# A change to a kernel

A Trainium2 kernel in raw Bass. Each change is traced through the code before it is run; then its result is given, and at the end why.

## The inputs

From the reference program:

~~~python
kernel_name = 'mk_adaln_ffn_d2_seqx_r8_380e8b'
~~~

The reference program's inputs, by name, type and shape:

~~~text
x: float32 [128, 32, 512]
cond_128: float32 [128, 128]
fside_S_0: float32 [32]
L0_cond_W0: float32 [128, 128]
L0_cond_b0: float32 [128]
L0_cond_W1: float32 [128, 128]
L0_cond_b1: float32 [128]
L0_cond_W2: float32 [128, 8]
L0_cond_b2: float32 [8]
L0_cond_weight: float32 [8, 32, 32, 1]
L0_cond_bias_k: float32 [8, 32]
L0_ffn_W_base: float32 [512, 512]
L0_ffn_b_base: float32 [512]
L0_ffn_lora_A: float32 [16, 8, 512]
L0_ffn_lora_B: float32 [16, 512, 8]
L0_ffn_router_W: float32 [16, 512]
L0_ffn_router_b: float32 [16]
L0_ffn_domain_prior: float32 [16]
L0_ffn_active: int32 [4]
L1_cond_weight: float32 [32, 8, 9]
L1_cond_c_weight: float32 [32, 128]
L1_ffn_base_W: float32 [512, 512]
L1_ffn_gate_W: float32 [28, 512]
L1_ffn_lora_A: float32 [28, 8, 512]
L1_ffn_lora_B: float32 [28, 512, 8]
~~~

## The kernel

This version passes the check below. Parts that the changes do not touch are left out, as marked.

~~~python
import numpy as np
import concourse.bass as bass
from concourse import mybir
from contextlib import ExitStack
P = 128
BATCH, CH, D = 128, 32, 512
BT = P // CH
NT = BATCH // BT
HC = D // P
NPH, NQ = 4, D // 4
GROUPS, GC, TAPS = 4, 8, 9
CG = BT * GROUPS
WIN = 12
KIM = WIN * GC
KC = KIM + BT
NQP = NQ + 2
E0, ACT0, R = 16, 4, 8
L0N = ACT0 * R
ZS = R + 1
Z0N = ACT0 * ZS
E1 = 28
L1N = E1 * R
H1N = L1N + E1
HB = L1N // 2
K1 = HB
K0 = 3 * L0N + 5
MK = 8
UA = 3
PHASED_OUT = True
SCALING = 2.0
EPS = 1e-12
UNROLL, LAG = 4, 2
C_COND, C_W0, C_W1, C_W2, C_B2, C_B0, C_B1, C_FS, C_CW = 0, 128, 256, 384, 392, 400, 401, 402, 434
C_END = C_CW + CH
class Tile:
    def __init__(self, i, c):
        self.i, self.c = i, c
    def __add__(self, n):
        return Tile(self.i, self.c + n)
    def n(self):
        return self.c if self.i is None else self.i * UNROLL + self.c
    def mod(self, m):
        return self.c % m
    def over(self, m):
        return self.c // m if self.i is None else self.i * (UNROLL // m) + self.c // m
    def count(self, of=1, part=1):
        return self.c * of + part if self.i is None else self.i * (UNROLL * of) + (self.c * of + part)
    def live(self):
        return self.i is not None or 0 <= self.c < NT
def steps(engine, step, first, last, loop_from, loops):
    for c in range(first, loop_from):
        step(Tile(None, c))
    with engine.Fori(0, loops) as i:
        for u in range(UNROLL):
            step(Tile(i, loop_from + u))
    for c in range(loop_from + loops * UNROLL, last + 1):
        step(Tile(None, c))
def build(nc, x, xt, pack, kw, rows_a, rows_b, router, active, b_base, w0, w1, a1, b1, wc, out):
    f32, f32r, i32, u32 = mybir.dt.float32, mybir.dt.float32r, mybir.dt.int32, mybir.dt.uint32
    ALU = mybir.AluOpType
    ACT = mybir.ActivationFunctionType
    X = mybir.AxisListType.X
    ctx = ExitStack()
    with ctx:
        def sb(name, shape, dt=f32):
            return ctx.enter_context(nc.sbuf_tensor(name, shape, dt))
        def pb(name, banks=1):
            return ctx.enter_context(nc.psum_tensor(name, [P, banks * 512], f32))
        def sem(name):
            return ctx.enter_context(nc.semaphore(name))
        scratch = nc.dram_tensor("x1_scratch", (NT, P, NPH, NQP), f32, kind="Internal").ap()
# ... lines 72 to 74 left out
        b1_sb = sb("b1_sb", [K1, 2, D])
# ... lines 76 to 88 left out
        b0_stack = sb("b0_stack", [K0, D], f32r)
        b1_hi = sb("b1_hi", [K1, 2, D], f32r)
        b1_lo = sb("b1_lo", [K1, 2, D], f32r)
        mix = sb("mix", [P, NT, P])
        mix_raw = sb("mix_raw", [P, CH // BT * BATCH])
        ident = sb("ident", [P, P])
        ident_r = sb("ident_r", [P, P], f32r)
        ones = sb("ones", [P, P])
        ones_r = sb("ones_r", [P, P], f32r)
        a0 = sb("a0", [P, HC, Z0N])
        minus_lo_row = sb("minus_lo_row", [P, 1])
        iota_e_i = sb("iota_e_i", [P, E1], i32)
        iota_e = sb("iota_e", [P, E1])
        m1 = sb("m1", [P, BATCH])
        m2 = sb("m2", [P, BATCH])
        am = sb("am", [P, MK])
        am_max = sb("am_max", [P, 1])
        am_exp = sb("am_exp", [P, MK])
        am_sum = sb("am_sum", [P, 1])
        am_rec = sb("am_rec", [P, 1])
        att = sb("att", [P, MK])
        att_t = sb("att_t", [P, BATCH])
        beta0 = sb("beta0", [P, NT])
        beta1 = sb("beta1", [P, CH])
        beta1_rows = sb("beta1_rows", [KC, NT, CH])
        beta5 = sb("beta5", [P, NT, 5])
        rs0 = sb("rs0", [P, Z0N])
        prior = sb("prior", [1, E0])
        prior_log = sb("prior_log", [1, E0])
        vall = sb("vall", [1, E0])
        vact = sb("vact", [1, ACT0])
        vrow = sb("vrow", [P, ACT0])
        z_add = sb("z_add", [P, NT, Z0N])
        x_sb = sb("x_sb", [P, 4, D])
        xt_sb = sb("xt_sb", [P, 4, HC * P])
        xt_hi = sb("xt_hi", [P, 2, HC * P], f32r)
        xt_lo = sb("xt_lo", [P, 2, HC * P], f32r)
        u_hi = sb("u_hi", [P, 4, Z0N + D], f32r)
        u_lo = sb("u_lo", [P, 4, Z0N + D], f32r)
        mix_hi = sb("mix_hi", [P, 4, P], f32r)
        mix_lo = sb("mix_lo", [P, 4, P], f32r)
        z0 = sb("z0", [P, Z0N])
        z0_nmax = sb("z0_nmax", [P, 1])
        z0_exp = sb("z0_exp", [P, ACT0])
        z0_sum = sb("z0_sum", [P, 1])
        z0_rec = sb("z0_rec", [P, 1])
        alpha = sb("alpha", [P, ACT0])
        g0 = sb("g0", [P, L0N])
        g0s = sb("g0s", [P, K0], f32r)
# ... lines 138 to 142 left out
        c1_lo = sb("c1_lo", [P, 2, NPH, P], f32r)
        logits = sb("logits", [P, E1])
        top = sb("top", [P, 8])
        top_i = sb("top_i", [P, 8], u32)
# ... lines 147 to 164 left out
        NY = D // 2
        ZA, ZB, ZE = 512 - Z0N - NY, 512, 512 + NY
        HALVES = {"a": (slice(ZA, ZB), slice(0, Z0N + NY)), "b": (slice(ZB, ZE), slice(Z0N + NY, Z0N + D))}
        p_z0 = p_y0[:, ZA:ZA + Z0N]
# ... lines 169 to 185 left out
        beta1_mm, beta1_done, beta0_mm, beta0_done = sem("beta1_mm"), sem("beta1_done"), sem("beta0_mm"), sem("beta0_done")
        beta1_moved, wc_beta_done = sem("beta1_moved"), sem("wc_beta_done")
        mix_mm, mix_act_done, mix_dve_done = sem("mix_mm"), sem("mix_act_done"), sem("mix_dve_done")
        raw_act_done, mix_rest_done = sem("raw_act_done"), sem("mix_rest_done")
# ... lines 190 to 196 left out
        b1_hi_done, b1_lo_done = sem("b1_hi_done"), sem("b1_lo_done")
        zrow_mm, rs0_done, vlog_done, vall_done = sem("zrow_mm"), sem("rs0_done"), sem("vlog_done"), sem("vall_done")
        vrow_done, z_mul_done, z_add_done = sem("vrow_done"), sem("z_mul_done"), sem("z_add_done")
        beta5_ones, beta5_hi, beta5_lo, beta5_done = sem("beta5_ones"), sem("beta5_hi"), sem("beta5_lo"), sem("beta5_done")
# ... lines 201 to 206 left out
        z0_mm, z0_done, z0_nmax_done, z0_exp_done = sem("z0_mm"), sem("z0_done"), sem("z0_nmax_done"), sem("z0_exp_done")
        z0_rec_done, alpha_done, g0_done, g0_hi_done = sem("z0_rec_done"), sem("alpha_done"), sem("g0_done"), sem("g0_hi_done")
        g0_lo_done, g0_beta_done = sem("g0_lo_done"), sem("g0_beta_done")
# ... lines 210 to 220 left out
        def is_last(tile):
            return tile.i is None and tile.c == NT - 1
        def at(tile, c):
            return tile.i is None and tile.c == c
        def y1_bank(tile):
            return p_u[:, 0:512] if is_last(tile) else p_y1
        def after(eng, semaphore, tile, ahead=0, of=1, part=1):
            t = tile + ahead
            if t.live():
                eng.wait_ge(semaphore, t.count(of, part))
        def after_dma(eng, semaphores, tile, ahead=0, count=16):
            t = tile + ahead
            if t.live():
                m = len(semaphores)
                eng.wait_ge(semaphores[t.mod(m)], (t.over(m) + 1) * count)
        p_mlp, p_vrow = p_y0[:, 512:512 + P], p_y0[:, 680:680 + ACT0]
        p_am, p_att, p_beta0 = p_t[:, 0:MK], p_t[0:MK, P:2 * P], p_t[:, 2 * P:2 * P + NT]
        p_beta1 = p_cv[:, 0:CH]
        p_rs0, p_rsw0 = p_cv[:, 0:Z0N], {"a": p_cv[:, Z0N:Z0N + NY], "b": p_t[:, 0:NY]}
        def by_phases(a):
            return a[:].rearrange("p (a r o) -> p a r o", r=NPH, o=GC)
        def by_group(a):
            return a.rearrange("p r (a o) -> p a r o", o=GC)
        def mix_blocks(tiles, n, b):
            rows = slice(b * CH, (b + 1) * CH)
            return (mix[rows, tiles, b * CH + n:(b + 1) * CH:BT],
                    p_mix[n * CH:(n + 1) * CH, :].rearrange("p (m t b) -> p t b m", b=BT, t=NT)[:, tiles, b])
        RAW = CH // BT * BATCH // 2
        def raw_blocks(n, b):
            rows = slice(b * CH, (b + 1) * CH)
            return (mix[rows, REST, b * CH + n:(b + 1) * CH:BT],
                    mix_raw[n * CH:(n + 1) * CH, :].rearrange("p (m t b) -> p t b m", b=BT, t=NT)[:, REST, b])
        def by_slot(z):
            return z.rearrange("p (s n) -> p s n", n=ZS)
        FIRST, REST = slice(0, UNROLL), slice(UNROLL, NT)
        W0_ORDER = (0, 2, 1, 3)
        MIX_FIRST, MIX_REST = BT * BT // 2, BT * BT
        @block.sync
        def _(sp):
            def load_w0(c):
                sp.dma_start(w_sb[:, c, :], w0[:, c * D:(c + 1) * D]).then_inc(ld_w0[c], 16)
            def load_xt(t):
                sp.dma_start(xt_sb[:, t % 4, :], xt[t]).then_inc(xt_loaded[t % 4], 16)
# ... lines 264 to 284 left out
            load_xt(3)
            sp.wait_ge(ld_rows_b, 16 * ACT0)
            for n in range(1, 3):
                sp.dma_start(b0_raw[n * L0N:(n + 1) * L0N], b0_raw[0:L0N]).then_inc(copied_b, 16)
# ... lines 289 to 296 left out
            b1_v = b1.rearrange("p (a d) -> p a d", a=2)
            sp.dma_start(b1_sb[:], b1_v).then_inc(ld_b1, 16)
            def step(s):
                if (s + -1).live():
                    v = s + -1
                    after_dma(sp, x1_stored, v)
                    after(sp, cv_mm, v, -2)
                    for j in range(WIN // NPH):
                        rows = slice(j * NPH * GC, (j + 1) * NPH * GC)
                        sp.dma_start(win[rows, v.mod(2)], windows[v.n()][:, :, j:j + NQ]).then_inc(win_loaded[v.mod(2)], 16)
                if (s + 2).live():
                    after(sp, x1_done, s, -2)
                    sp.dma_start(x_sb[:, (s + 2).mod(4), :], x_v[(s + 2).n()]).then_inc(x_loaded[(s + 2).mod(4)], 16)
                if (s + 5).live():
                    t = s + 5
                    after(sp, xt_lo_done, t, -4)
                    sp.dma_start(xt_sb[:, t.mod(4), :], xt[t.n()]).then_inc(xt_loaded[t.mod(4)], 16)
                if (s + -3).live():
                    v = s + -3
                    after(sp, y_done, v)
                    sp.dma_start(out_v[v.n()], y_sb[:, v.mod(2), :]).then_inc(y_stored[v.mod(2)], 16)
                if s.live():
                    after(sp, x1_done, s)
                    sp.dma_start(scratch[s.n()], x1[:, s.mod(4)]).then_inc(x1_stored[s.mod(4)], 16)
            steps(sp, step, 0, NT + 2, 3, 6)
            for n in range(2):
                sp.wait_ge(y_stored[n], 16 * NT // 2)
        @block.gpsimd
        def _(pool):
# ... lines 326 to 343 left out
            def zero_mix(groups):
                for n in groups:
                    pool.memset(mix[:, n * UNROLL:(n + 1) * UNROLL, :], 0.0).then_inc(mix_zeroed, 1)
            zero_mix(range(0, 3))
            pool.wait_ge(ld_act, 16)
            experts = [pool.value_load(act_sb[0:1, k:k + 1], min_val=0, max_val=E0 - 1) for k in range(ACT0)]
            pool.wait_ge(ld_rows_a, 16)
            for k in range(ACT0):
                pool.tensor_copy(a0[:, :, k * ZS:(k + 1) * ZS], rows_sb[:, :, bass.ds(experts[k], 1), :].rearrange("p c e n -> p c (e n)")
                                 ).then_inc(a0_done, 1)
            pool.wait_ge(vlog_done, 1)
            pool.tensor_tensor(vall[:], prior_log[:], rt_sb[:, 0], ALU.add).then_inc(vall_done, 1)
            pool.wait_ge(vall_done, 1)
            for k in range(ACT0):
                pool.tensor_copy(vact[:, k:k + 1], vall[:, bass.ds(experts[k], 1)]).then_inc(vact_done, 1)
            zero_mix(range(3, NT // UNROLL))
            def step(s):
                if s.live():
                    if at(s, 0):
                        pool.wait_ge(beta5_done, 1)
                    after(pool, wc_beta_done, s, -1)
                    after(pool, g0_tr, s, -1)
                    pool.tensor_copy(g0s[:, 3 * L0N:K0], beta5[:, s.n(), :]).then_inc(g0_beta_done, 1)
                    if at(s, 1):
                        pool.wait_ge(raw_act_done, 2)
                        pool.wait_ge(mix_zeroed, NT // UNROLL)
                    if at(s, 1) or at(s, 2):
                        pool.wait_ge(g0_beta_done, s.c + 1)
                        for n in range(2 * s.c - 2, 2 * s.c):
                            for b in range(BT):
                                pool.tensor_copy(*raw_blocks(n, b)).then_inc(mix_rest_done, 1)
                                pool.wait_ge(mix_rest_done, n * BT + b + 1)
                if s.live():
                    if at(s, 0):
                        pool.wait_ge(beta1_moved, 16 * BT)
                    if at(s, 1) or at(s, 2):
                        pool.wait_ge(mix_rest_done, MIX_REST // 2 * s.c)
                    after(pool, g0_beta_done, s)
                    after(pool, cv_mm, s, -2)
                    pool.tensor_copy(wc_sb[KIM:KC, s.mod(2)].rearrange("b g (r o) -> b g r o", r=NPH),
                                     beta1_rows[KIM:KC, s.n(), :].rearrange("b (g o) -> b g o", g=GROUPS).unsqueeze(2)
                                     .to_broadcast([BT, GROUPS, NPH, GC])).then_inc(wc_beta_done, 1)
                if at(s, 1):
                    pool.wait_ge(b1_hi_done, 1)
                    pool.wait_ge(wc_beta_done, 2)
                    pool.tensor_tensor(b1_lo[:], b1_sb[:], b1_hi[:].bitcast(f32), ALU.subtract).then_inc(b1_lo_done, 1)
                    pool.wait_ge(b1_lo_done, 1)
            steps(pool, step, 0, NT + 1, 3, 6)
        @block.scalar
        def _(act):
            act.dma_start(rt_sb[:], router.rearrange("p (a e) -> p a e", a=2)).then_inc(ld_rt, 16)
            def xt_high(t):
                after_dma(act, xt_loaded, t)
                after(act, u_mm["a"], t, -2)
                after(act, u_mm["b"], t, -2)
                nc.scalar.copy(xt_hi[:, t.mod(2)], xt_sb[:, t.mod(4)]).then_inc(xt_hi_done, 1)
            def mix_high(t):
                if t.i is None and t.c in (0, UNROLL):
                    if t.c == 0:
                        act.wait_ge(mix_act_done, MIX_FIRST)
                        act.wait_ge(mix_dve_done, MIX_FIRST)
                    else:
                        act.wait_ge(mix_rest_done, MIX_REST)
                after(act, mixed_mm, t, -4)
                nc.scalar.copy(mix_hi[:, t.mod(4)], mix[:, t.n(), :]).then_inc(mixt_hi_done, 1)
            def u_high(t, half):
                banks, cols = HALVES[half]
                after(act, u_mm[half], t)
                after(act, mixed_mm, t, -4)
                nc.scalar.copy(u_hi[:, t.mod(4), cols], p_u[:, banks]).then_inc(u_hi_done[half], 1)
            def mix_copies(tiles, ns):
                for n in ns:
                    for b in range(BT):
                        nc.scalar.copy(*mix_blocks(tiles, n, b)).then_inc(mix_act_done, 1)
            def w0_high(c):
                act.wait_ge(ld_w0[c], 16)
                nc.scalar.copy(w0_hi[:, c, Z0N:Z0N + D], w_sb[:, c]).then_inc(w0_hi_act, 1)
            act.wait_ge(eps_done, 1)
            nc.scalar.activation(prior_log[:], prior[:], ACT.Ln).then_inc(vlog_done, 1)
# ... lines 423 to 431 left out
            xt_high(second)
            act.wait_ge(a0_done, ACT0)
            nc.scalar.copy(w0_hi[:, :, 0:Z0N], a0[:]).then_inc(a0_hi_done, 1)
            act.wait_ge(ident_done, 1)
            nc.scalar.copy(win[KIM:KC, 1].rearrange("k (b g) q -> k b (g q)", g=GROUPS),
                           ident[KIM:KC, KIM:KC].unsqueeze(2).to_broadcast([BT, BT, GROUPS * NQ])).then_inc(batch_rows_done, 1)
            u_high(first, "b")
            act.wait_ge(mix_zeroed, 1)
# ... lines 440 to 443 left out
            act.wait_ge(rsw0_mm, 1)
            nc.scalar.copy(b0_raw[3 * L0N:3 * L0N + 3, NY:D], p_rsw0["b"][3 * L0N:3 * L0N + 3]).then_inc(rsw0b_done, 1)
            xt_high(third)
            u_high(second, "b")
            act.wait_ge(rs0_done, 1)
            nc.scalar.copy(b0_raw[3 * L0N:3 * L0N + 3, 0:NY], p_rsw0["a"][3 * L0N:3 * L0N + 3]).then_inc(rsw0_done, 1)
            act.wait_ge(rsw0_done, 1)
            act.wait_ge(rsw0b_done, 1)
            act.wait_ge(ld_rows_b, 16 * ACT0)
            act.wait_ge(copied_b, 16 * 4)
            nc.scalar.copy(b0_round[:], b0_raw[:]).then_inc(b0_round_done, 1)
            mix_high(second)
            def step(s):
# ... lines 457 to 459 left out
                def c1_high(v):
                    after(act, c1_tr, v)
                    after(act, y1_mm, v, -2)
                    nc.scalar.copy(by_group(c1_hi[:, v.mod(2)]), by_phases(c1)).then_inc(c1_hi_done, 1)
                def z0_exponent(v):
                    after(act, z0_nmax_done, v)
                    nc.scalar.activation(z0_exp[:], by_slot(z0[:])[:, :, R], ACT.Exp, bias=z0_nmax[:],
                                         accum_out=z0_sum[:]).then_inc(z0_exp_done, 1)
                def g0t_copied(v):
                    after(act, g0_tr, v)
                    nc.scalar.copy(g0t[:], p_g0t).then_inc(g0t_done, 1)
                def t_exponent(v):
                    after(act, ntop_done, v)
                    nc.scalar.activation(t_exp[:], top[:, 0:2], ACT.Exp, bias=ntop[:],
                                         accum_out=t_sum[:]).then_inc(t_exp_done, 1)
                def w1_high(n):
                    half = slice(n * HC // 2, (n + 1) * HC // 2)
                    act.wait_ge(ld_w1, 16)
                    nc.scalar.copy(w1_hi[:, half], w_sb[:, half]).then_inc(w1_hi_done, 1)
                def raw_copied(n):
                    half = slice(n * RAW, (n + 1) * RAW)
                    nc.scalar.copy(mix_raw[:, half], p_mix[:, half]).then_inc(raw_act_done, 1)
# ... lines 482 to 505 left out
                elif at(s, 2):
                    u_high(s + 3, "b")
                    act.wait_ge(ld_b1, 16)
                    nc.scalar.copy(b1_hi[:], b1_sb[:]).then_inc(b1_hi_done, 1)
                    c1_high(s + -LAG)
                    u_high(s + 3, "a")
# ... lines 512 to 514 left out
                    g0t_copied(s)
                    act.wait_ge(mix_zeroed, NT // UNROLL)
                    mix_high(s + 2)
                else:
# ... lines 519 to 541 left out
        def _(dve):
            V = nc.vector
            V.memset(ones[:], 1.0).then_inc(ones_done, 1)
            dve.wait_ge(ones_done, 1)
            V.tensor_copy(ones_r[:], ones[:]).then_inc(ones_r_done, 1)
            V.memset(beta5[:, :, 3:5], 1.0).then_inc(beta5_ones, 1)
            dve.wait_ge(ld_rt, 16)
            V.tensor_scalar(prior[:], rt_sb[:, 1], EPS, None, ALU.add).then_inc(eps_done, 1)
            dve.wait_ge(ident_done, 1)
            V.tensor_copy(ident_r[:], ident[:]).then_inc(ident_r_done, 1)
            dve.wait_ge(iotas_done, 1)
            V.tensor_copy(iota_e[:], iota_e_i[:]).then_inc(iota_e_done, 1)
            V.tensor_copy(win[KIM:KC, 0].rearrange("k (b g) q -> k b (g q)", g=GROUPS),
                          ident[KIM:KC, KIM:KC].unsqueeze(2).to_broadcast([BT, BT, GROUPS * NQ])).then_inc(batch_rows_0, 1)
            def xt_low(t):
                after(dve, xt_hi_done, t)
                V.tensor_tensor(xt_lo[:, t.mod(2)], xt_sb[:, t.mod(4)], xt_hi[:, t.mod(2)].bitcast(f32),
                                ALU.subtract).then_inc(xt_lo_done, 1)
            first, second, third = (Tile(None, t) for t in range(3))
            def mix_low(t, wait=None):
                after(dve, mixt_hi_done, t)
                if wait is not None:
                    wait()
                V.tensor_tensor(mix_lo[:, t.mod(4)], mix[:, t.n(), :], mix_hi[:, t.mod(4)].bitcast(f32),
                                ALU.subtract).then_inc(mixt_lo_done, 1)
            def w0_high(c, n):
                dve.wait_ge(ld_w0[c], 16)
                V.tensor_copy(w0_hi[:, c, Z0N:Z0N + D], w_sb[:, c]).then_inc(w0_hi_dve, 1)
                dve.wait_ge(w0_hi_dve, n)
            def w0_low(c):
                V.tensor_tensor(w0_lo[:, c, Z0N:Z0N + D], w_sb[:, c], w0_hi[:, c, Z0N:Z0N + D].bitcast(f32),
                                ALU.subtract).then_inc(w0_lo_done, 1)
            def u_low(t, half):
                banks, cols = HALVES[half]
                after(dve, u_hi_done[half], t)
                V.tensor_tensor(u_lo[:, t.mod(4), cols], p_u[:, banks], u_hi[:, t.mod(4), cols].bitcast(f32),
                                ALU.subtract).then_inc(u_lo_done[half], 1)
            def mix_copies(tiles, ns):
                for n in ns:
                    for b in range(BT):
                        V.tensor_copy(*mix_blocks(tiles, n, b)).then_inc(mix_dve_done, 1)
            def w1_low(n):
                half = slice(n * HC // 2, (n + 1) * HC // 2)
                dve.wait_ge(w1_hi_done, n + 1)
                V.tensor_tensor(w1_lo[:, half], w_sb[:, half], w1_hi[:, half].bitcast(f32),
                                ALU.subtract).then_inc(w1_lo_done, 1)
            def z_rows(tiles, n):
                count = tiles.stop - tiles.start
                V.tensor_tensor(z_add[:, tiles], rs0[:].unsqueeze(1).to_broadcast([P, count, Z0N]),
                                beta0[:, tiles].unsqueeze(2).to_broadcast([P, count, Z0N]), ALU.mult).then_inc(z_mul_done, 1)
                dve.wait_ge(z_mul_done, n)
                logits = z_add[:, tiles].rearrange("p t (s n) -> p t s n", n=ZS)[:, :, :, R]
                V.tensor_tensor(logits, logits, vrow[:].unsqueeze(1).to_broadcast([P, count, ACT0]),
                                ALU.add).then_inc(z_add_done, 1)
            after_dma(dve, xt_loaded, first)
            V.tensor_copy(xt_hi[:, 0], xt_sb[:, 0]).then_inc(xt_hi_done, 1)
            dve.wait_ge(ld_pack, 16)
            w0_high(0, 1)
            w0_low(0)
            dve.wait_ge(am_mm, 1)
            V.tensor_tensor(am[:], p_am, pack_sb[:, C_B2:C_B2 + MK], ALU.add).then_inc(am_done, 1)
            dve.wait_ge(am_done, 1)
            V.tensor_reduce(am_max[:], am[:], X, ALU.max, negate=True).then_inc(am_max_done, 1)
            w0_high(2, 2)
            w0_low(2)
            xt_low(first)
            dve.wait_ge(beta1_mm, 1)
            V.tensor_tensor(beta1[:], p_beta1, pack_sb[:, C_FS:C_FS + CH], ALU.add).then_inc(beta1_done, 1)
            dve.wait_ge(am_exp_done, 1)
            V.reciprocal(am_rec[:], am_sum[:]).then_inc(am_rec_done, 1)
            dve.wait_ge(am_rec_done, 1)
            V.tensor_scalar(att[:], am_exp[:], am_rec[:], None, ALU.mult).then_inc(att_done, 1)
            dve.wait_ge(w0_hi_act, 1)
            w0_low(1)
            dve.wait_ge(att_t_mm, 1)
            dve.wait_ge(att_t_zeroed, 1)
            V.tensor_copy(att_t[0:MK], p_att).then_inc(att_t_done, 1)
            dve.wait_ge(w0_hi_act, 2)
            w0_low(3)
            dve.wait_ge(beta0_mm, 1)
            V.tensor_copy(beta0[:], p_beta0).then_inc(beta0_done, 1)
            dve.wait_ge(a0_hi_done, 1)
            V.tensor_tensor(w0_lo[:, :, 0:Z0N], a0[:], w0_hi[:, :, 0:Z0N].bitcast(f32), ALU.subtract).then_inc(a0_lo_done, 1)
            xt_low(second)
            u_low(first, "b")
            dve.wait_ge(mix_zeroed, 1)
            dve.wait_ge(mix_mm, 1)
            mix_copies(FIRST, range(BT // 2, BT))
            u_low(first, "a")
            mix_low(first)
            dve.wait_ge(vrow_mm, 1)
            V.tensor_copy(vrow[:], p_vrow).then_inc(vrow_done, 1)
            dve.wait_ge(zrow_mm, 1)
            V.tensor_copy(rs0[:], p_rs0).then_inc(rs0_done, 1)
            dve.wait_ge(rs0_done, 1)
            dve.wait_ge(vrow_done, 1)
            z_rows(FIRST, 1)
            dve.wait_ge(beta0_done, 1)
            V.tensor_copy(beta5[:, :, 0].bitcast(f32r), beta0[:]).then_inc(beta5_hi, 1)
            dve.wait_ge(beta5_hi, 1)
            V.tensor_tensor(beta5[:, :, 1], beta0[:], beta5[:, :, 0], ALU.subtract).then_inc(beta5_lo, 1)
            dve.wait_ge(beta5_lo, 1)
            dve.wait_ge(beta5_ones, 1)
            V.tensor_copy(beta5[:, :, 2], beta5[:, :, 0]).then_inc(beta5_done, 1)
            u_low(second, "b")
            def step(s):
                def output(v):
                    after(dve, y1_mm, v)
                    after_dma(dve, y_stored, v, -2)
                    V.tensor_tensor(y_sb[:, v.mod(2), :].rearrange("p (f q) -> p f q", f=NPH),
                                    y1_bank(v).rearrange("p (f q) -> p f q", f=NPH), x1[:, v.mod(4), :, 1:1 + NQ],
                                    ALU.add).then_inc(y_done, 1)
                def residual(v):
                    after(dve, y0_mm, v)
                    after_dma(dve, x_loaded, v)
                    after_dma(dve, x1_stored, v, -4)
                    V.tensor_tensor(x1[:, v.mod(4), :, 1:1 + NQ], p_x1.rearrange("p (f q) -> p f q", q=NQ),
                                    x_sb[:, v.mod(4), :].rearrange("p (f q) -> p f q", f=NPH), ALU.add).then_inc(x1_done, 1)
                def c1_transposed(v):
                    after(dve, cv_mm, v)
                    after(dve, c1_hi_done, v, -1)
                    after(dve, c1_lo_done, v, -1)
                    V.transpose(c1[:], p_cv).then_inc(c1_tr, 1)
                def c1_low(v):
                    after(dve, c1_hi_done, v)
                    V.tensor_tensor(by_group(c1_lo[:, v.mod(2)]), by_phases(c1),
                                    by_group(c1_hi[:, v.mod(2)].bitcast(f32)), ALU.subtract).then_inc(c1_lo_done, 1)
                def g1t_low(v):
                    after(dve, g1t_hi_done, v)
                    V.tensor_tensor(g1t_lo[:], p_g1t, g1t_hi[:].bitcast(f32), ALU.subtract).then_inc(g1t_lo_done, 1)
                def z0_logits(v):
                    after(dve, z0_mm, v)
                    if at(v, 0):
                        dve.wait_ge(z_add_done, 1)
                    V.tensor_tensor(z0[:], p_z0, z_add[:, v.n(), :], ALU.add).then_inc(z0_done, 1)
                    after(dve, z0_done, v)
                    V.tensor_reduce(z0_nmax[:], by_slot(z0[:])[:, :, R], X, ALU.max, negate=True).then_inc(z0_nmax_done, 1)
                def g0_scaled(v):
                    after(dve, z0_exp_done, v)
                    V.reciprocal(z0_rec[:], z0_sum[:]).then_inc(z0_rec_done, 1)
                    after(dve, z0_rec_done, v)
                    V.tensor_scalar(alpha[:], z0_exp[:], z0_rec[:], SCALING, ALU.mult, ALU.mult).then_inc(alpha_done, 1)
                    after(dve, alpha_done, v)
                    V.tensor_tensor(g0[:].rearrange("p (s r) -> p s r", r=R), by_slot(z0[:])[:, :, 0:R],
                                    alpha[:].unsqueeze(2).to_broadcast([P, ACT0, R]), ALU.mult).then_inc(g0_done, 1)
                    after(dve, g0_done, v)
                    after(dve, g0_tr, v, -1)
                    V.tensor_copy(g0s[:, 0:3 * L0N].rearrange("p (a n) -> p a n", n=L0N)[:, 0:3:2, :],
                                  g0[:].unsqueeze(1).to_broadcast([P, 2, L0N])).then_inc(g0_hi_done, 1)
                    after(dve, g0_hi_done, v)
                    V.tensor_tensor(g0s[:, L0N:2 * L0N], g0[:], g0s[:, 0:L0N].bitcast(f32), ALU.subtract).then_inc(g0_lo_done, 1)
                ahead = at(s, NT - 2) or is_last(s)
                early = at(s, 0) or at(s, 1)
                if at(s, 0):
                    z0_logits(s)
# ... lines 697 to 701 left out
                    V.scalar_tensor_tensor(b0_stack[:], b0_round[:].bitcast(f32), minus_lo_row[0:K0], b0_raw[:],
                                           ALU.mult, ALU.add).then_inc(b0_done, 1)
                    mix_low(s + 1)
                    u_low(s + 2, "b")
# ... lines 706 to 709 left out
                elif at(s, 1):
                    z0_logits(s)
                    u_low(s + 2, "b")
                    g0_scaled(s)
                    u_low(s + 2, "a")
                    mix_low(s + 1)
                    u_low(s + 3, "b")
                    xt_low(s + 4)
                    dve.wait_ge(a1_hi_done, 1)
                    V.tensor_tensor(a1_lo[:], a1_sb[:], a1_hi[:].bitcast(f32), ALU.subtract).then_inc(a1_lo_done, 1)
                    u_low(s + 3, "a")
                    w1_low(0)
                elif at(s, 2):
                    u_low(s + 3, "b")
                    residual(s + -1)
                    c1_transposed(s + -LAG)
                    w1_low(1)
                    c1_low(s + -LAG)
                    z0_logits(s)
                    u_low(s + 3, "a")
                    g0_scaled(s)
                    mix_low(s + 1)
                else:
                    if (s + -LAG).live() and not is_last(s + -LAG):
                        c1_transposed(s + -LAG)
                    if (s + -3).live() and not is_last(s + -LAG):
                        g1t_low(s + -3)
                    if s.live() and not is_last(s):
                        z0_logits(s)
                    if (s + -LAG).live() and not is_last(s + -LAG):
                        c1_low(s + -LAG)
                    if s.live() and not is_last(s):
                        g0_scaled(s)
                if is_last(s):
                    residual(s)
                if (s + -3).live() and not is_last(s + -LAG):
                    output(s + -3)
                if at(s, NT - 2):
                    residual(s)
                if not early and not at(s, 2) and (s + 4).live():
                    xt_low(s + 4)
                if (s + -LAG).live():
# ... lines 752 to 754 left out
                    after(dve, h1_mm, v)
                    V.tensor_copy(logits[:], p_h1[:, L1N:H1N]).then_inc(logits_done, 1)
                    if not at(s, 2) and (s + 2).live():
                        mix_low(s + 2, lambda: after(dve, logits_done, v))
                    else:
                        after(dve, logits_done, v)
                    V.max(top[:], logits[:]).then_inc(top_done, 1)
                    after(dve, top_done, v)
                    V.tensor_scalar(ntop[:], top[:, 0:1], -1.0, None, ALU.mult).then_inc(ntop_done, 1)
                    V.max_index(top_i[:], top[:], logits[:]).then_inc(top_i_done, 1)
                    after(dve, top_i_done, v)
                    V.tensor_copy(top_f[:], top_i[:, 0:2]).then_inc(top_f_done, 1)
# ... lines 767 to 772 left out
                    after(dve, t_rec_done, v)
                    V.tensor_scalar(prob[:], t_exp[:], t_rec[:], SCALING, ALU.mult, ALU.mult).then_inc(prob_done, 1)
                    after(dve, prob_done, v)
                    after(dve, top_f_done, v)
                    V.tensor_scalar(gate_a[:], iota_e[:], top_f[:, 0:1], prob[:, 0:1], ALU.is_equal, ALU.mult).then_inc(gate_a_done, 1)
                    V.tensor_scalar(gate_b[:], iota_e[:], top_f[:, 1:2], prob[:, 1:2], ALU.is_equal, ALU.mult).then_inc(gate_b_done, 1)
                    after(dve, gate_a_done, v)
                    after(dve, gate_b_done, v)
                    V.tensor_tensor(gate[:], gate_a[:], gate_b[:], ALU.add).then_inc(gate_done, 1)
                    after(dve, gate_done, v)
                    after(dve, g1_tr, v, -1)
                    V.tensor_tensor(g1[:].rearrange("p a (e r) -> p a e r", r=R),
                                    p_h1[:, 0:L1N].rearrange("p (a e r) -> p a e r", a=2, r=R),
                                    gate[:].rearrange("p (a e) -> p a e", a=2).unsqueeze(3).to_broadcast([P, 2, E1 // 2, R]),
                                    ALU.mult).then_inc(g1_done, 1)
                    if is_last(v + 1):
                        c1_low(v + 1)
                if is_last(s + -LAG):
                    output(s + -3)
                if at(s, NT - 2):
                    z0_logits(s + 1)
                    g0_scaled(s + 1)
                if not early and not at(s, 2) and (s + UA).live():
                    u_low(s + UA, "b")
                    u_low(s + UA, "a")
                if not early and not ahead and s.live():
                    residual(s)
                if at(s, 2):
                    xt_low(s + 4)
                    mix_low(s + 2)
                    z_rows(REST, 2)
                    dve.wait_ge(z_add_done, 2)
            dve.wait_ge(x1_padded, 2)
            steps(dve, step, 0, NT + 2, 3, 6)
        @block.tensor
        def _(pe):
            mm = nc.tensor.matmul
            def hi_passes(psum, operands, start):
                for n, (lhs_hi, _, rhs_hi, rhs_lo) in enumerate(operands):
                    mm(psum, lhs_hi, rhs_hi, start=start and n == 0, stop=False)
                    mm(psum, lhs_hi, rhs_lo, start=False, stop=False)
            def lo_passes(psum, operands, stop):
                for n, (_, lhs_lo, rhs_hi, _) in enumerate(operands):
                    last = mm(psum, lhs_lo, rhs_hi, start=False, stop=stop and n == len(operands) - 1)
                return last
            def column_sums(psum, rows, hi, lo):
                for c in range(HC):
                    mm(psum, ones_r[:, 0:rows], hi[:, c], start=c == 0, stop=False)
                    last = mm(psum, ones_r[:, 0:rows], lo[:, c], start=False, stop=c == HC - 1)
                return last
            def u_operands(t, cols):
                slot = t.mod(2)
                return [(xt_hi[:, slot, c * P:(c + 1) * P], xt_lo[:, slot, c * P:(c + 1) * P], w0_hi[:, c, cols], w0_lo[:, c, cols])
                        for c in range(HC)]
            def u_half(t, half):
                banks, cols = HALVES[half]
                after(pe, xt_hi_done, t)
                after(pe, u_lo_done[half], t, -1)
                hi_passes(p_u[:, banks], u_operands(t, cols), True)
                after(pe, xt_lo_done, t)
                lo_passes(p_u[:, banks], u_operands(t, cols), True).then_inc(u_mm[half], 1)
            pe.wait_ge(ones_done, 1)
            def keep_busy(n):
                for _ in range(n):
                    mm(p_u[:, 0:P], ones[:], ones[:], start=True, stop=True)
# ... lines 838 to 851 left out
            def first_chunk(n):
                c = W0_ORDER[n]
                pe.wait_ge(w0_lo_done, n + 1)
                hi_passes(p_u[:, banks], u_operands(first, cols)[c:c + 1], n == 0)
# ... lines 856 to 876 left out
            after(pe, xt_lo_done, first)
            lo_passes(p_u[:, banks], u_operands(first, cols), True).then_inc(u_mm["b"], 1)
            pe.wait_ge(beta0_done, 1)
            pe.wait_ge(ones_r_done, 1)
            column_sums(p_rsw0["b"], P, w0_hi[:, :, cols], w0_lo[:, :, cols]).then_inc(rsw0_mm, 1)
            pe.wait_ge(a0_lo_done, 1)
            u_half(first, "a")
            pe.wait_ge(vact_done, ACT0)
            mm(p_vrow, ones[0:1, :], vact[:], start=True, stop=True).then_inc(vrow_mm, 1)
            pe.wait_ge(beta1_done, 1)
            _, cols = HALVES["a"]
            column_sums(p_cv[:, 0:Z0N + NY], P, w0_hi[:, :, cols], w0_lo[:, :, cols]).then_inc(zrow_mm, 1)
            u_half(Tile(None, 1), "b")
            def step(s):
                def mixing(v):
                    slot = v.mod(4)
                    if at(v, 0):
                        pe.wait_ge(vrow_done, 1)
                    after(pe, u_lo_done["a"], v)
                    after(pe, u_lo_done["b"], v)
# ... lines 897 to 903 left out
                def transpose_g0(v):
                    after(pe, g0_lo_done, v)
                    after(pe, g0_beta_done, v)
                    if at(v, 0):
                        pe.wait_ge(beta0_done, 1)
                        pe.wait_ge(ident_r_done, 1)
                    mm(p_g0t, g0s[:], ident_r[:], start=True, stop=True).then_inc(g0_tr, 1)
                def low_rank_0(v):
                    after(pe, g0t_done, v)
                    if at(v, 0):
                        pe.wait_ge(b0_done, 1)
                    mm(p_y0[:, ZA + Z0N:ZB], g0t[:], b0_stack[:, 0:NY], start=False, stop=True, skip_group_check=True)
                    mm(p_y0[:, ZB:ZE], g0t[:], b0_stack[:, NY:D], start=False, stop=True).then_inc(y0_mm, 1)
                def conv(v):
                    after_dma(pe, win_loaded, v, 0, 16 * (WIN // NPH))
                    after(pe, c1_tr, v, -1)
                    after(pe, wc_beta_done, v)
                    if at(v, 0):
                        pe.wait_ge(ld_wc, 32)
                        pe.wait_ge(batch_rows_done, 1)
                        pe.wait_ge(batch_rows_0, 1)
                        pe.wait_ge(rsw0_done, 1)
                    for g in range(GROUPS):
                        for j in range(P // CH):
                            rows = slice(j * CH, (j + 1) * CH)
                            last = mm(p_cv[rows, :].rearrange("p (b g m) -> p b g m", b=BT, g=GROUPS)[:, :, g], wc_sb[:, v.mod(2), g, :],
                                      win[:, v.mod(2)].rearrange("p (b g) q -> p b g q", g=GROUPS)[:, :, g, rows],
                                      start=True, stop=True)
                    last.then_inc(cv_mm, 1)
                def transpose_g1(v):
                    after(pe, g1_done, v)
                    after(pe, g1t_lo_done, v, -1)
                    if at(v, 0):
                        pe.wait_ge(rsw0b_done, 1)
                    for a in range(2):
                        last = nc.tensor.transpose(p_g1t[:, a, :], g1[:, a, :], ident[:])
                    last.then_inc(g1_tr, 1)
                def low_rank_1(v, between=lambda: None):
                    ranks = [(g1t_hi[:, a, :], g1t_lo[:, a, :], b1_hi[:, a, :], b1_lo[:, a, :]) for a in range(2)]
                    after(pe, g1t_hi_done, v)
                    hi_passes(y1_bank(v), ranks, False)
                    after(pe, g1t_lo_done, v)
                    between()
                    lo_passes(y1_bank(v), ranks, True).then_inc(y1_mm, 1)
                def lows_1(v):
                    lows = [(c1_hi[:, v.mod(2), c, :], c1_lo[:, v.mod(2), c, :], a1_hi[:, c, :], a1_lo[:, c, :]) for c in range(HC)]
                    after(pe, c1_hi_done, v)
                    after(pe, g1_done, v, -1)
                    if at(v, 0):
                        pe.wait_ge(a1_lo_done, 1)
                        pe.wait_ge(mix_act_done, MIX_FIRST)
                        pe.wait_ge(mix_dve_done, MIX_FIRST)
                        pe.wait_ge(raw_act_done, 2)
                    hi_passes(p_h1[:, 0:H1N], lows, True)
                    after(pe, c1_lo_done, v)
                    lo_passes(p_h1[:, 0:H1N], lows, True).then_inc(h1_mm, 1)
                def base_1(v, between=lambda: None):
                    full = [(c1_hi[:, v.mod(2), c, :], c1_lo[:, v.mod(2), c, :], w1_hi[:, c, :], w1_lo[:, c, :]) for c in range(HC)]
                    if at(v, 0):
                        pe.wait_ge(w1_lo_done, 2)
                    elif not is_last(v):
                        after(pe, y_done, v, -1)
                    hi_passes(y1_bank(v), full, True)
                    between()
                    lo_passes(y1_bank(v), full, False)
# ... lines 969 to 1028 left out
                else:
                    if s.live():
                        mixing(s)
                    low_rank_1(s + -3)
                    lows_1(s + -LAG)
                    t = s + UA
                    if t.live():
                        u_half(t, "b")
                        transpose_g0(s)
                        u_half(t, "a")
                        low_rank_0(s)
                    base_1(s + -LAG)
                    conv(s + -1)
                    transpose_g1(s + -LAG)
                if at(s, 2):
                    pe.wait_ge(b1_lo_done, 1)
            steps(pe, step, 0, NT + 1, 3, 6)
def by_phase(a):
    return np.ascontiguousarray(a.reshape(*a.shape[:-1], NQ, NPH).swapaxes(-1, -2)).reshape(a.shape)
def lay_out(i):
    f = np.float32
    pack = np.zeros((P, C_END), f)
    pack[:, C_COND:C_COND + BATCH] = i["cond_128"].T
    pack[:, C_W0:C_W0 + P] = i["L0_cond_W0"]
    pack[:, C_W1:C_W1 + P] = i["L0_cond_W1"]
    pack[:, C_W2:C_W2 + MK] = i["L0_cond_W2"]
    pack[:, C_B2:C_B2 + MK] = i["L0_cond_b2"][None, :]
    pack[:, C_B0] = i["L0_cond_b0"]
    pack[:, C_B1] = i["L0_cond_b1"]
    pack[:, C_FS:C_FS + CH] = i["fside_S_0"][None, :]
    pack[:, C_CW:C_CW + CH] = i["L1_cond_c_weight"].T
    kw = np.concatenate([i["L0_cond_weight"].reshape(MK, CH * CH), i["L0_cond_bias_k"]], 1)
    rows_a = np.concatenate([i["L0_ffn_lora_A"], i["L0_ffn_router_W"][:, None, :]], 1)
    rows_a = rows_a.reshape(E0, ZS, HC, P).transpose(3, 2, 0, 1).reshape(P, -1)
    rows_b = by_phase(i["L0_ffn_lora_B"].transpose(0, 2, 1).reshape(P, D)).reshape(E0, R * D)
    router = np.concatenate([i["L0_ffn_router_b"], i["L0_ffn_domain_prior"]])[None, :]
    w0 = by_phase(i["L0_ffn_W_base"].T).reshape(HC, P, D).transpose(1, 0, 2)
    w1 = by_phase(i["L1_ffn_base_W"].T).reshape(NQ, NPH * D)
# ... lines 1067 to 1083 left out
def kernel(**inputs):
    import concourse.bacc as bacc
    from concourse.bass_utils import run_bass_kernel_spmd
    arrays = lay_out({k: np.asarray(v) for k, v in inputs.items()})
    nc = bacc.Bacc("TRN2", target_bir_lowering=False, num_devices=1)
    args = {n: nc.dram_tensor(f"in_{n}", a.shape, mybir.dt.from_np(a.dtype), kind="ExternalInput").ap()
            for n, a in arrays.items()}
    out = nc.dram_tensor("out", (BATCH, CH, D), mybir.dt.float32, kind="ExternalOutput").ap()
    build(nc, out=out, **args)
    r = run_bass_kernel_spmd(nc, [{f"in_{n}": a for n, a in arrays.items()}], core_ids=[0])
    phased = r.results[0]["out"].reshape(BATCH, CH, NPH, NQ)
    return np.ascontiguousarray(phased.swapaxes(-1, -2)).reshape(BATCH, CH, D)
~~~

## The check

Each version is built for the chip and then run in the instruction-level simulator with its race detector on. The run must end, and the outputs must be finite and agree with the reference within bounds. A version can fail by a data race, a semaphore race, a deadlock, NaN or inf, wrong values, a read of memory that it has not written, or a refusal by the build. The simulator fills memory that was never written with NaN and refuses most reads of bytes that still belong to an earlier tile. The race detector takes semaphore waits and drains, with what follows from them, as order. Queue order serves between TensorE's matmuls and transposes, except in the row-tile case below; on another engine it does not order a compute instruction's write after an earlier compute instruction's read, whatever the distance. It also counts as data races, when nothing orders them, two engines on one PSUM bank and 32-partition quadrant, reads included; two matmuls from different row tiles of one tiling mode into one bank and quadrant; and two Pool instructions in which different Q7 cores both read or both write the same 16 partitions, the cores being counted from each operand's start partition. A wait on an engine's compute instruction covers its earlier compute instructions. Most reads of SBUF or PSUM bytes last written under another tensor's name are refused, padding included.

## Change 1, to the kernel above

~~~diff
--- before.py
+++ after.py
@@ -108,7 +108,7 @@
         am_rec = sb("am_rec", [P, 1])
         att = sb("att", [P, MK])
         att_t = sb("att_t", [P, BATCH])
-        beta0 = sb("beta0", [P, NT])
+        beta0 = sb("beta0", [P, NT, 1])
         beta1 = sb("beta1", [P, CH])
         beta1_rows = sb("beta1_rows", [KC, NT, CH])
         beta5 = sb("beta5", [P, NT, 5])
@@ -118,7 +118,7 @@
         vall = sb("vall", [1, E0])
         vact = sb("vact", [1, ACT0])
         vrow = sb("vrow", [P, ACT0])
-        z_add = sb("z_add", [P, NT, Z0N])
+        z_add = sb("z_add", [P, 2, Z0N])
         x_sb = sb("x_sb", [P, 4, D])
         xt_sb = sb("xt_sb", [P, 4, HC * P])
         xt_hi = sb("xt_hi", [P, 2, HC * P], f32r)
@@ -357,6 +357,16 @@
             for k in range(ACT0):
                 pool.tensor_copy(vact[:, k:k + 1], vall[:, bass.ds(experts[k], 1)]).then_inc(vact_done, 1)
             zero_mix(range(3, NT // UNROLL))
+            def z_row(t):
+                after(pool, z0_done, t, -2)
+                pool.tensor_tensor(z_add[:, t.mod(2)], rs0[:], beta0[:, t.n(), :].to_broadcast([P, Z0N]), ALU.mult).then_inc(z_mul_done, 1)
+                after(pool, z_mul_done, t)
+                logits = z_add[:, t.mod(2)].rearrange("p (s n) -> p s n", n=ZS)[:, :, R]
+                pool.tensor_tensor(logits, logits, vrow[:], ALU.add).then_inc(z_add_done, 1)
+            pool.wait_ge(beta0_done, 1)
+            pool.wait_ge(rs0_done, 1)
+            pool.wait_ge(vrow_done, 1)
+            z_row(Tile(None, 0))
             def step(s):
                 if s.live():
                     if at(s, 0):
@@ -364,20 +374,20 @@
                     after(pool, wc_beta_done, s, -1)
                     after(pool, g0_tr, s, -1)
                     pool.tensor_copy(g0s[:, 3 * L0N:K0], beta5[:, s.n(), :]).then_inc(g0_beta_done, 1)
+                    if (s + 1).live():
+                        z_row(s + 1)
                     if at(s, 1):
                         pool.wait_ge(raw_act_done, 2)
                         pool.wait_ge(mix_zeroed, NT // UNROLL)
-                    if at(s, 1) or at(s, 2):
-                        pool.wait_ge(g0_beta_done, s.c + 1)
-                        for n in range(2 * s.c - 2, 2 * s.c):
+                        pool.wait_ge(g0_beta_done, 2)
+                        pool.wait_ge(z_add_done, 3)
+                        for n in range(BT):
                             for b in range(BT):
                                 pool.tensor_copy(*raw_blocks(n, b)).then_inc(mix_rest_done, 1)
                                 pool.wait_ge(mix_rest_done, n * BT + b + 1)
                 if s.live():
                     if at(s, 0):
                         pool.wait_ge(beta1_moved, 16 * BT)
-                    if at(s, 1) or at(s, 2):
-                        pool.wait_ge(mix_rest_done, MIX_REST // 2 * s.c)
                     after(pool, g0_beta_done, s)
                     after(pool, cv_mm, s, -2)
                     pool.tensor_copy(wc_sb[KIM:KC, s.mod(2)].rearrange("b g (r o) -> b g r o", r=NPH),
@@ -386,8 +396,10 @@
                 if at(s, 1):
                     pool.wait_ge(b1_hi_done, 1)
                     pool.wait_ge(wc_beta_done, 2)
-                    pool.tensor_tensor(b1_lo[:], b1_sb[:], b1_hi[:].bitcast(f32), ALU.subtract).then_inc(b1_lo_done, 1)
-                    pool.wait_ge(b1_lo_done, 1)
+                    for n in range(BT):
+                        a, cols = n // 2, slice(n % 2 * NY, (n % 2 + 1) * NY)
+                        pool.tensor_tensor(b1_lo[:, a, cols], b1_sb[:, a, cols], b1_hi[:, a, cols].bitcast(f32), ALU.subtract).then_inc(b1_lo_done, 1)
+                        pool.wait_ge(b1_lo_done, n + 1)
             steps(pool, step, 0, NT + 1, 3, 6)
         @block.scalar
         def _(act):
@@ -585,14 +597,6 @@
                 dve.wait_ge(w1_hi_done, n + 1)
                 V.tensor_tensor(w1_lo[:, half], w_sb[:, half], w1_hi[:, half].bitcast(f32),
                                 ALU.subtract).then_inc(w1_lo_done, 1)
-            def z_rows(tiles, n):
-                count = tiles.stop - tiles.start
-                V.tensor_tensor(z_add[:, tiles], rs0[:].unsqueeze(1).to_broadcast([P, count, Z0N]),
-                                beta0[:, tiles].unsqueeze(2).to_broadcast([P, count, Z0N]), ALU.mult).then_inc(z_mul_done, 1)
-                dve.wait_ge(z_mul_done, n)
-                logits = z_add[:, tiles].rearrange("p t (s n) -> p t s n", n=ZS)[:, :, :, R]
-                V.tensor_tensor(logits, logits, vrow[:].unsqueeze(1).to_broadcast([P, count, ACT0]),
-                                ALU.add).then_inc(z_add_done, 1)
             after_dma(dve, xt_loaded, first)
             V.tensor_copy(xt_hi[:, 0], xt_sb[:, 0]).then_inc(xt_hi_done, 1)
             dve.wait_ge(ld_pack, 16)
@@ -619,7 +623,7 @@
             dve.wait_ge(w0_hi_act, 2)
             w0_low(3)
             dve.wait_ge(beta0_mm, 1)
-            V.tensor_copy(beta0[:], p_beta0).then_inc(beta0_done, 1)
+            V.tensor_copy(beta0[:, :, 0], p_beta0).then_inc(beta0_done, 1)
             dve.wait_ge(a0_hi_done, 1)
             V.tensor_tensor(w0_lo[:, :, 0:Z0N], a0[:], w0_hi[:, :, 0:Z0N].bitcast(f32), ALU.subtract).then_inc(a0_lo_done, 1)
             xt_low(second)
@@ -633,13 +637,10 @@
             V.tensor_copy(vrow[:], p_vrow).then_inc(vrow_done, 1)
             dve.wait_ge(zrow_mm, 1)
             V.tensor_copy(rs0[:], p_rs0).then_inc(rs0_done, 1)
-            dve.wait_ge(rs0_done, 1)
-            dve.wait_ge(vrow_done, 1)
-            z_rows(FIRST, 1)
             dve.wait_ge(beta0_done, 1)
-            V.tensor_copy(beta5[:, :, 0].bitcast(f32r), beta0[:]).then_inc(beta5_hi, 1)
+            V.tensor_copy(beta5[:, :, 0].bitcast(f32r), beta0[:, :, 0]).then_inc(beta5_hi, 1)
             dve.wait_ge(beta5_hi, 1)
-            V.tensor_tensor(beta5[:, :, 1], beta0[:], beta5[:, :, 0], ALU.subtract).then_inc(beta5_lo, 1)
+            V.tensor_tensor(beta5[:, :, 1], beta0[:, :, 0], beta5[:, :, 0], ALU.subtract).then_inc(beta5_lo, 1)
             dve.wait_ge(beta5_lo, 1)
             dve.wait_ge(beta5_ones, 1)
             V.tensor_copy(beta5[:, :, 2], beta5[:, :, 0]).then_inc(beta5_done, 1)
@@ -671,9 +672,8 @@
                     V.tensor_tensor(g1t_lo[:], p_g1t, g1t_hi[:].bitcast(f32), ALU.subtract).then_inc(g1t_lo_done, 1)
                 def z0_logits(v):
                     after(dve, z0_mm, v)
-                    if at(v, 0):
-                        dve.wait_ge(z_add_done, 1)
-                    V.tensor_tensor(z0[:], p_z0, z_add[:, v.n(), :], ALU.add).then_inc(z0_done, 1)
+                    after(dve, z_add_done, v)
+                    V.tensor_tensor(z0[:], p_z0, z_add[:, v.mod(2), :], ALU.add).then_inc(z0_done, 1)
                     after(dve, z0_done, v)
                     V.tensor_reduce(z0_nmax[:], by_slot(z0[:])[:, :, R], X, ALU.max, negate=True).then_inc(z0_nmax_done, 1)
                 def g0_scaled(v):
@@ -723,8 +723,8 @@
                     u_low(s + 3, "b")
                     residual(s + -1)
                     c1_transposed(s + -LAG)
+                    c1_low(s + -LAG)
                     w1_low(1)
-                    c1_low(s + -LAG)
                     z0_logits(s)
                     u_low(s + 3, "a")
                     g0_scaled(s)
@@ -800,8 +800,6 @@
                 if at(s, 2):
                     xt_low(s + 4)
                     mix_low(s + 2)
-                    z_rows(REST, 2)
-                    dve.wait_ge(z_add_done, 2)
             dve.wait_ge(x1_padded, 2)
             steps(dve, step, 0, NT + 2, 3, 6)
         @block.tensor
@@ -1041,7 +1039,7 @@
                     conv(s + -1)
                     transpose_g1(s + -LAG)
                 if at(s, 2):
-                    pe.wait_ge(b1_lo_done, 1)
+                    pe.wait_ge(b1_lo_done, BT)
             steps(pe, step, 0, NT + 1, 3, 6)
 def by_phase(a):
     return np.ascontiguousarray(a.reshape(*a.shape[:-1], NQ, NPH).swapaxes(-1, -2)).reshape(a.shape)
~~~

### Trace

1. The hunks, in order.
- `beta0` becomes `[P, NT, 1]`.
- `z_add` becomes `[P, 2, Z0N]`, two slots of 36 columns.
- Pool gains `z_row`: it writes `z_add` from `rs0`, `beta0` and `vrow`, waits on `z0_done` and `z_mul_done`, and increments `z_mul_done` and `z_add_done`. `z_row(0)` runs before the loop.
- The Pool step calls `z_row(s + 1)`. All 16 `raw_blocks` copies move to step 1, after `z_add_done >= 3`.
- The `mix_rest_done` waits before the `wc_sb` copy go.
- The `b1_lo` subtract becomes four pieces, so `b1_lo_done` reaches 4.
- DVE loses `z_rows`.
- The `beta0` write and both `beta5` reads use `beta0[:, :, 0]`. `z_rows(FIRST, 1)` goes, with the DVE waits on `rs0_done` and `vrow_done`.
- `z0_logits` waits `z_add_done` per tile and reads slot `v.mod(2)`.
- DVE step 2 swaps `c1_low` and `w1_low(1)`.
- `z_rows(REST, 2)` and its wait go.
- PE waits `b1_lo_done >= BT`.

2. Constants: BT = 4, NT = 32, Z0N = 36, NY = 256, K1 = 112, KIM = 96, KC = 100. Pool runs steps 0–2 unrolled, 3–26 in the `Fori`, and 27–33 unrolled.

3. Do the `z_add` counts agree? `z_row(t)` runs once per tile: t = 0 in the prologue, t = s+1 for s = 0..30. After tile t both semaphores stand at t+1, which is `t.count()`. In the loop at i = 0, u = 0, t has c = 4, slot 0, and waits `z0_done >= 3` (tile 2). At i = 5, u = 3, t = 27, slot 1, and the wait is `z0_done >= 26`. At s = 31, tile 32 is not live. The slot comes from `c % 2`, which is right because UNROLL = 4 is even. `z_add_done >= 3` at step 1 counts tiles 0, 1 and 2, all issued by then.

4. Is slot reuse ordered? The DVE read of tile t-2 increments `z0_done`, and `after(pool, z0_done, t, -2)` waits for it. That read followed `after(dve, z_add_done, v)`, so Pool's earlier write of the slot is covered too. The add follows the multiply through `after(pool, z_mul_done, t)`. Both hazards on `z_add` close.

5. Operands and first writers. `rs0`, `beta0` and `vrow` are written by DVE, and Pool waits on `rs0_done`, `beta0_done` and `vrow_done` before `z_row(0)`. All are SBUF, so the ban on GpSimd access to PSUM does not apply. `beta0[:, :, 0]` covers all 32 columns. The multiply fills all 36 columns of a slot before the strided add. The values equal those of the old `z_rows`. The four `b1_lo` pieces, a in {0, 1} with columns 0:256 and 256:512, cover `[112, 2, 512]`.

6. The removed DVE waits. DVE no longer reads `rs0` or `vrow`. ACT still has `act.wait_ge(rs0_done, 1)` and PE has `pe.wait_ge(vrow_done, 1)`, so the PSUM sources stay guarded.

7. Can step 1 on Pool deadlock? Pool now blocks on `b1_hi_done >= 1` before it issues anything for tile 2 except `z_row(2)`, as before. `z_row(2)` is issued in step 1 ahead of the `raw_act_done` and `b1_hi_done` waits, and of the other engines' semaphores it waits itself only for `z0_done >= 1`. So DVE's `z0_logits(2)` is not held by those waits. `z_row(3)` is issued in step 2, after `b1_hi_done`, which ACT raises in its step 2 after `u_high(s + 3, "b")`; DVE needs it only in step 3. `z_row(0)` follows the `zero_mix` memsets in the queue and needs DVE's prologue, which needs only `mix_zeroed >= 1`, issued earlier. ACT's `mix_rest_done >= 16` is now met earlier. The ACT and PE steps 0–2 are partly left out; the printed lines show no cycle.

8. Pool neighbours under the Q7 rule. The check counts as a race two Pool instructions in which different cores both read or both write the same 16 partitions, with cores counted from the operand's start partition. The Trainium skill, "GPSIMD Engine Reference", states that consecutive Pool instructions are no barrier between cores and that a Pool instruction that reads partitions a different core wrote in the preceding one needs a semaphore wait. The operands of `z_row` start at partition 0, so core k serves partitions 16k..16k+15. The `wc_sb[KIM:KC]` copy reads and writes from partition 96, counted as core 0, while `z_row` serves 96..111 with core 6. The passing code orders this pairing both ways even for different tensors: `after(pool, wc_beta_done, s, -1)` stands before the `g0s` copy and `after(pool, g0_beta_done, s)` before the `wc_sb` copy. The stated rule is likewise about partitions, not bytes.

9. Is `z_row(s + 1)` ordered against the `wc_sb` copies? Against the copy of step s-1: `after(pool, wc_beta_done, s, -1)` comes first, so that side closes. Against the copy of step s, in step 0 the queue is the `g0s` copy, the multiply of `z_row(1)`, the wait `z_mul_done >= 2`, the add (raising `z_add_done` to 2), then `beta1_moved >= 64`, `g0_beta_done >= 1`, and the `wc_sb` copy. The `cv_mm` wait is not live for tile -2. `g0_beta_done >= 1` covers the `g0s` copy and what precedes it, not the later add. `beta1_moved` counts DMAs, with increments of 16, that move `beta1`; nothing printed ties them to an add for tile 1. So the add, which reads and writes partitions 96..111 on core 6, and the `wc_sb` copy, on partitions 96..99 as core 0, have no wait between them.

10. Other trips. Step 1 is closed by `pool.wait_ge(z_add_done, 3)` and the per-copy waits up to `mix_rest_done >= 16`, which also replace the removed waits. In step 2, the add for tile 3 is followed by `g0_beta_done >= 3` and `cv_mm >= 1`; `conv(0)` does not follow from tile 3's add. In a middle trip, s = 12, the waits are `g0_beta_done >= 13` and `cv_mm >= 11`, while the add is for tile 13. The gap recurs up to s = 30.

11. `b1_lo`. Each piece starts at partition 0, follows `wc_beta_done >= 2`, and is waited on at once. PE waits for 4 at the end of its step 2, before `low_rank_1(0)` in step 3. No wait names a value that two orders could meet, since one engine increments it.

12. The DVE swap. `c1_low` keeps `c1_hi_done` and `w1_low(1)` keeps `w1_hi_done >= 2`. The ACT lines that place `w1_high(1)` are left out; each call keeps its own wait. SBUF use falls by 30 × 144 bytes per partition.

13. Weighing. The counts, slot reuse, initial writes and values hold, and no deadlock shows in the printed lines. The fault found is the unordered pair on Pool: the `vrow` add of `z_row(s + 1)` and the `wc_sb[KIM:KC]` copy, on different cores over partitions 96..111. It is present on every schedule from step 0. The remaining doubt is whether the detector also requires overlapping bytes. The forecast is a data race at Pool step 0.

Verdict before the run: it fails with a data race (chance of passing: 17 in 100).

### Result

The version failed with a data race.

~~~text
RaceCondition: Serialization hazard (Pool instruction with Q7 core 6 reading SBUF partitions 96-111 then Pool instruction with Q7 core 0 reading SBUF partitions 96-111): the earlier instruction is Pool instruction #38 and engine Pool is only synchronized with Pool instructions through #37 when the current instruction issues; two Q7 cores both reading, or both writing, the same 16 SBUF partitions at the same time can corrupt data and hang the Pool engine (seen on trn2 hardware). Make the Pool engine wait for the earlier instruction's completion before it issues the current one.
Earlier instruction:
I-547 :  PL TensorTensor wait:S[z_mul_done]>=2 out=[dt.float32@z_add_set+44:[[72, 128], [9, 4]]] in=[dt.float32@z_add_set+44:[[72, 128], [9, 4]], dt.float32@vrow_set:[[4, 128], [1, 4]]] op=AluOpType.add  update:S[z_add_done]++1
Current instruction:
I-550 :  PL TensorCopy wait:S[g0_beta_done]>=1 out=[dt.float32@wc_sb_set+24576:[[256, 4], [1, 128]]] in=[dt.float32@beta1_rows_set+98304:[[1024, 4], [8, 4], [0, 4], [1, 8]]]  update:S[wc_beta_done]++1
~~~

## Trying a fix

Step 9 found this fault. Pool #38, `I-547`, is the `vrow` add of `z_row(1)`, with core 6 on partitions 96-111; `I-550` is the step 0 `wc_sb` copy, with core 0 there. `g0_beta_done` reaches only #37, so the copy needs `z_add_done` for tile s + 1.

~~~diff
--- before.py
+++ after.py
@@ -390,4 +390,5 @@
                         pool.wait_ge(beta1_moved, 16 * BT)
                     after(pool, g0_beta_done, s)
+                    after(pool, z_add_done, s, 1)
                     after(pool, cv_mm, s, -2)
                     pool.tensor_copy(wc_sb[KIM:KC, s.mod(2)].rearrange("b g (r o) -> b g r o", r=NPH),
~~~

The new wait asks for s + 2 on `z_add_done`, exactly the count after `z_row(s + 1)`, so the add and everything before it on Pool end before the `wc_sb` copy. At s = 31 tile 32 is not live, and step 30 already waited for tile 31. The add stands ahead of the wait in Pool's own queue, so no new cycle arises. The remaining risk is a second fault, such as one in the left-out start-up lines, that the race hid. Chance of passing: 88 in 100.

The patched version passed the check.

The run confirms that the added wait removes the race and that no second fault shows in the check; the patched version was not run on a chip. It cures the fault. It gives up the overlap of the add with the `wc_sb` copy and keeps the whole change. A wait right after `z_row(s + 1)` would also serve. "`g0_beta_done` reaches only #37" is false: it covers the `g0s` copy, while `z_mul_done` covers the multiply between.

## Why change 1 failed

The rule comes from the check and the message: two Pool instructions in which different Q7 cores both read, or both write, the same 16 partitions need a wait between them, whatever the tensors. Before the change the `g0s` copy was, in step 0, the last Pool compute instruction before the `wc_sb` copy, so `after(pool, g0_beta_done, s)` sufficed. In steps 1 and 2 the `raw_blocks` copies stood between, each with its own `mix_rest_done` wait. The message reports corruption and hangs on trn2 hardware.

The trace in hindsight. Step 9 decided it. One sentence of step 7 is false: DVE's prologue does not need only `mix_zeroed >= 1` from Pool, since its `vrow_mm` wait rests on PE's wait for `vact_done` and its `a0_hi_done` wait on ACT's wait for `a0_done`; Pool issues both before `z_row(0)`, so the conclusion of that step stands. The result settles the doubt of step 13: the detector needs no overlapping bytes, since the clash is read against read in different tensors. Steps 7 and 12 rested on left-out ACT and PE lines, and step 9 on the left-out DMAs behind `beta1_moved`; the message confirms that they gave no order. The patched version passed with the added wait in steps 0 to 30, but no run shows by itself that the race recurs in later trips (step 10).

To carry over. When a Pool instruction is inserted ahead of a Pool instruction whose operand starts at a different partition, check whether different Q7 cores both read, or both write, the same 16 partitions in the two. If they do, the later one needs a wait that covers the new instruction, for example on its own semaphore or on that of a Pool compute instruction after it, or an explicit drain. An existing wait covers only instructions up to the one it names.
